# A change to a kernel

A Trainium2 kernel in Tile. Each change is traced through the code before it is run; then its result is given, and at the end why.

## The inputs

From the reference program:

~~~python
kernel_name = 'mk_hybrid_d1_jaxref_r8_c2da5f'
~~~

The reference program's inputs, by name, type and shape:

~~~text
L0_attn_a_x: float32 [16, 512, 128]
L0_attn_a_ln0_w: float32 [128]
L0_attn_a_ln0_b: float32 [128]
L0_attn_a_ln1_w: float32 [4, 128]
L0_attn_a_ln1_b: float32 [4, 128]
L0_attn_a_ln2_w: float32 [4, 128]
L0_attn_a_ln2_b: float32 [4, 128]
L0_attn_a_time_decay: float32 [4, 128]
L0_attn_a_time_first: float32 [4, 128]
L0_attn_a_tmk: float32 [4, 128]
L0_attn_a_tmv: float32 [4, 128]
L0_attn_a_tmr: float32 [4, 128]
L0_attn_a_Wk: float32 [4, 128, 128]
L0_attn_a_Wv: float32 [4, 128, 128]
L0_attn_a_Wr: float32 [4, 128, 128]
L0_attn_a_Wo: float32 [4, 128, 128]
L0_attn_a_cmk: float32 [4, 128]
L0_attn_a_cmr: float32 [4, 128]
L0_attn_a_Wck: float32 [4, 512, 128]
L0_attn_a_Wcv: float32 [4, 128, 512]
L0_attn_a_Wcr: float32 [4, 128, 128]
L0_attn_b_w_qkv: float32 [192, 128]
L0_attn_b_w_out: float32 [128, 64]
L0_attn_b_b_out: float32 [128]
L0_ffn_w_gate: float32 [352, 128]
L0_ffn_w_up: float32 [352, 128]
L0_ffn_w_down: float32 [128, 352]
~~~

## The kernel

This version passes the check below.

~~~python
from contextlib import ExitStack
import numpy as np
import concourse.bass as bass
import concourse.tile as tile
from concourse import mybir
from concourse._compat import with_exitstack
F32 = mybir.dt.float32
F32R = mybir.dt.float32r
BF16 = mybir.dt.bfloat16
I32 = mybir.dt.int32
AF = mybir.ActivationFunctionType
ALU = mybir.AluOpType
AX = mybir.AxisListType
P = 128
L = 4
NSEQ = 16
T = 512
NT = T // P
C = 128
FF = 512
NF = FF // P
DI = 64
I = 352
BLK = 16
EPS = 1e-5
NEG = -1e38
GS = 4
NG = NSEQ // GS
WK, WV, WR, WO, WCK, WCV, WCR = 0, 128, 256, 384, 512, 1024, 1536
WCOLS = 1664
V_LN1W, V_LN1B, V_LN2W, V_LN2B, V_TD, V_TF, V_TMK, V_TMV, V_TMR, V_CMK, V_CMR = range(11)
NV = 11
K_ID, K_TRI, K_ROWS, K_SEL = 0, 128, 256, 768
KCOLS = 769
SET_E = "natural_log_exp_and_others"
SET_S = "sigmoid_and_others"
SET_F = "silu_and_others"
C22 = float(2**22)
class Phases:
    def __init__(self, tc):
        self.tc, self.nc = tc, tc.nc
        self.members, self.load = [], None
    def begin(self, name):
        load = self.nc.scalar.preload_act_table_set(name)
        for m in self.members:
            self._after(load, m)
        self.members, self.load = [], load
    def _after(self, ins, prev):
        self.tc.add_manual_dep(
            ins.ins,
            prev.ins.name,
            mybir.DependencyInfo(mybir.DependencyClass.NoSync, mybir.DependencyReason.DATA),
            reason="table order",
        )
    def act(self, *a, **k):
        i = self.nc.scalar.activation(*a, **k)
        self._after(i, self.load)
        self.members.append(i)
        return i
@with_exitstack
def hybrid(ctx: ExitStack, tc: tile.TileContext, d):
    nc = tc.nc
    v, s, g, pe = nc.vector, nc.scalar, nc.gpsimd, nc.tensor
    ph = Phases(tc)
    cp = ctx.enter_context(tc.tile_pool(name="const", bufs=1))
    xp = ctx.enter_context(tc.tile_pool(name="x", bufs=1))
    sm = ctx.enter_context(tc.tile_pool(name="small", bufs=3))
    ps = ctx.enter_context(tc.tile_pool(name="ps", bufs=1, space=bass.MemoryType.PSUM))
    cst = cp.tile([P, KCOLS], F32, name="cst")
    nc.sync.dma_start(cst, d["cst"])
    ident = cst[:, K_ID:K_ID + P]
    vec = cp.tile([P, L * NV], F32, name="vec")
    nc.sync.dma_start(vec, d["vec"])
    x = []
    for q in range(NSEQ):
        x.append(xp.tile([P, NT, C], F32, name=f"x{q}"))
    xin = d["x"].rearrange("p (q t c) -> p q t c", q=NSEQ, t=NT)
    xout = d["out"].rearrange("p (q t c) -> p q t c", q=NSEQ, t=NT)
    rows = cp.tile([4, T], F32R, name="rows")
    v.tensor_copy(rows, cst[0:4, K_ROWS:K_ROWS + T])
    nhalf = cp.tile([P, 16], F32, name="nhalf")
    g.memset(nhalf, -0.5)
    wdec = cp.tile([P, L], F32, name="wdec")
    def col(l, k):
        return vec[:, l * NV + k:l * NV + k + 1]
    def trps(name):
        return ps.tile([P, T], F32, name=name, tag="tr", bufs=2)
    def mmps(name):
        return ps.tile([P, T], F32, name=name, tag="mm", bufs=2)
    def blps(name):
        return ps.tile([P, T], F32, name=name, tag="bl", bufs=2)
    def sgps(name):
        return ps.tile([P, T], F32, name=name, tag="sg", bufs=2)
    def stats(src, twice=False):
        n = len(src)
        st = sm.tile([P, n, 6], F32, name="st", tag="st")
        for i, t in enumerate(src):
            v.bn_stats(st[:, i, :], t)
        me, ve, mo, vo = (st[:, :, k] for k in (1, 2, 4, 5))
        w = sm.tile([P, 6, n], F32, name="stw", tag="stw")
        sm_, df, m2, rs, nm, r2 = (w[:, k, :] for k in range(6))
        g.tensor_tensor(df, me, mo, ALU.subtract)
        g.tensor_tensor(sm_, me, mo, ALU.add)
        g.tensor_tensor(m2, ve, vo, ALU.add)
        g.tensor_tensor(df, df, df, ALU.mult)
        g.tensor_scalar(m2, m2, 1.0 / C, 0.0 if twice else EPS, ALU.mult, ALU.add)
        g.tensor_scalar(df, df, 0.25, 0.0, ALU.mult, ALU.add)
        g.tensor_tensor(m2, m2, df, ALU.add)
        if twice:
            g.tensor_scalar(df, m2, 1.0, EPS, ALU.mult, ALU.add)
            g.tensor_tensor(r2, df, nhalf[:, :n], ALU.pow)
            g.tensor_tensor(m2, m2, r2, ALU.mult)
            g.tensor_tensor(m2, m2, r2, ALU.mult)
            g.tensor_scalar(m2, m2, 1.0, EPS, ALU.mult, ALU.add)
            g.tensor_tensor(rs, m2, nhalf[:, :n], ALU.pow)
            g.tensor_tensor(rs, rs, r2, ALU.mult)
            g.tensor_scalar(nm, sm_, -0.5, 0.0, ALU.mult, ALU.add)
            return rs, nm
        g.tensor_tensor(rs, m2, nhalf[:, :n], ALU.pow)
        g.tensor_tensor(nm, sm_, rs, ALU.mult)
        g.tensor_scalar(nm, nm, -0.5, 0.0, ALU.mult, ALU.add)
        return rs, nm
    def normalise(dst, src, rs, nm, k, eng):
        if eng == "act":
            s.activation(dst, src, AF.Identity, bias=nm[:, k:k + 1], scale=rs[:, k:k + 1])
        else:
            v.tensor_scalar(dst, src, rs[:, k:k + 1], nm[:, k:k + 1], ALU.mult, ALU.add)
    def norm_T(q, rs, nm, k0, pool, eng):
        n = pool.tile([P, NT, C], F32, name="n", tag="n", bufs=3)
        for t in range(NT):
            normalise(n[:, t, :], x[q][:, t, :], rs, nm, k0 + t, eng)
        tp = trps("ntr")
        for t in range(NT):
            pe.transpose(tp[:, t * P:(t + 1) * P], n[:, t, :], ident)
        return tp
    with ExitStack() as lx:
        wp = lx.enter_context(tc.tile_pool(name="lw", bufs=2))
        fp = lx.enter_context(tc.tile_pool(name="front", bufs=1))
        ep = lx.enter_context(tc.tile_pool(name="wkv", bufs=1))
        mp = lx.enter_context(tc.tile_pool(name="cm", bufs=2))
        lnb = cp.tile([P, 2, C], F32, name="lnb")
        nc.sync.dma_start(lnb[:, 0, :], d["ln0"][0:1, :].to_broadcast([P, C]))
        nc.sync.dma_start(lnb[:, 1, :], d["ln0"][1:2, :].to_broadcast([P, C]))
        W = {}
        def weights(l):
            raw = wp.tile([P, WCOLS], F32, name="raw", tag="raw")
            nc.sync.dma_start(raw, d["wts"][l])
            wf = wp.tile([P, 3, 2, 2, P], F32R, name="wf", tag="wf")
            b4 = wp.tile([P, 3, 4], F32, name="b4", tag="b4")
            sc = wp.tile([P, 16], F32, name="sc", tag="sc")
            w1, b1 = col(l, V_LN1W), col(l, V_LN1B)
            for j, (o, tm) in enumerate(((WK, V_TMK), (WV, V_TMV), (WR, V_TMR))):
                t1, t2 = sc[:, 4 * j:4 * j + 1], sc[:, 4 * j + 1:4 * j + 2]
                g.tensor_scalar(t1, col(l, tm), w1, 0.0, ALU.mult, ALU.add)
                g.tensor_tensor(t2, w1, t1, ALU.subtract)
                for m, t in enumerate((t1, t2)):
                    full = wp.tile([P, P], F32, name="wfull", tag="wfull")
                    v.tensor_scalar(full, raw[:, o:o + P], t, None, ALU.mult)
                    v.tensor_copy(wf[:, j, m, 0, :], full)
                    v.tensor_tensor(wf[:, j, m, 1, :], full, wf[:, j, m, 0, :], ALU.subtract)
                g.tensor_copy(b4[:, j, 0:1], b1)
                g.tensor_copy(b4[:, j, 1:2], b1)
                g.tensor_scalar(b4[:, j, 2:3], col(l, tm), -1.0, b1, ALU.add, ALU.mult)
                g.tensor_copy(b4[:, j, 3:4], b4[:, j, 2:3])
            bp = trps("bias")
            for j, o in enumerate((WK, WV, WR)):
                pe.matmul(bp[0:4, j * P:(j + 1) * P], lhsT=b4[:, j, :], rhs=raw[:, o:o + P], start=True, stop=True)
            bh = wp.tile([4, 3 * P], F32R, name="bh", tag="bh")
            br = wp.tile([4, 3 * P], F32R, name="br", tag="br")
            v.tensor_copy(bh, bp[0:4, 0:3 * P])
            v.scalar_tensor_tensor(br, bh, cst[0:4, K_SEL:K_SEL + 1], bp[0:4, 0:3 * P], ALU.mult, ALU.add)
            for j, m in enumerate((V_CMK, V_CMR)):
                g.tensor_scalar(sc[:, 12 + j:13 + j], col(l, m), -1.0, 1.0, ALU.mult, ALU.add)
            W[l] = (raw, wf, br, sc)
        def project(out, l, j, hi, lo):
            _, wf, br, _ = W[l]
            pe.matmul(out, lhsT=br[:, j * P:(j + 1) * P], rhs=rows, start=True, stop=False)
            for m in range(2):
                sl = slice(1 - m, 1 - m + T)
                pe.matmul(out, lhsT=wf[:, j, m, 0, :], rhs=hi[:, sl], start=False, stop=False)
                pe.matmul(out, lhsT=wf[:, j, m, 0, :], rhs=lo[:, sl], start=False, stop=False)
                pe.matmul(out, lhsT=wf[:, j, m, 1, :], rhs=hi[:, sl], start=False, stop=m == 1)
        F = {}
        def front_a(st_):
            l, gr = divmod(st_, NG)
            for pr in range(GS // 2):
                qs = [gr * GS + 2 * pr, gr * GS + 2 * pr + 1]
                rs, nm = stats([x[q][:, t, :] for q in qs for t in range(NT)])
                for i, q in enumerate(qs):
                    tp = norm_T(q, rs, nm, i * NT, fp, "act")
                    hi = fp.tile([P, T + 2], F32R, name="hi", tag="hi", bufs=6)
                    lo = fp.tile([P, T + 2], F32R, name="lo", tag="lo", bufs=6)
                    s.copy(hi[:, 0:1], zero)
                    s.copy(lo[:, 0:1], zero)
                    s.copy(hi[:, 1:T + 1], tp)
                    v.tensor_tensor(lo[:, 1:T + 1], tp, hi[:, 1:T + 1], ALU.subtract)
                    F[(st_, q)] = [hi, lo, None]
        def front_s(st_):
            l, gr = divmod(st_, NG)
            for q in range(gr * GS, gr * GS + GS):
                hi, lo, _ = F[(st_, q)]
                rp = sgps("r")
                project(rp, l, 2, hi, lo)
                sg = fp.tile([P, T], F32, name="sg", tag="sg", bufs=6)
                ph.act(sg, rp, AF.Sigmoid)
                F[(st_, q)][2] = sg
        def wkv(st_):
            l, gr = divmod(st_, NG)
            raw = W[l][0]
            wd, u = wdec[:, l:l + 1], col(l, V_TF)
            N = T
            for q in range(gr * GS, gr * GS + GS):
                hi, lo, sg = F.pop((st_, q))
                kp, vp = mmps("k"), mmps("v")
                project(kp, l, 0, hi, lo)
                project(vp, l, 1, hi, lo)
                def tl(nm_, w=N, bufs=2):
                    return ep.tile([P, w], F32, name=nm_, tag=nm_, bufs=bufs)
                pt = tl("pt", N + 1)
                g.memset(pt[:, 0:1], NEG)
                v.tensor_tensor_scan(pt[:, 1:N + 1], wd.to_broadcast([P, N]), kp, NEG, ALU.add, ALU.max)
                dn = tl("dn")
                v.tensor_tensor(dn, kp, pt[:, 0:N], ALU.subtract)
                e1b, e2b, e1 = tl("e1b"), tl("e2b"), tl("e1")
                v.tensor_scalar(e1b, dn, wd, 0.0, ALU.subtract, ALU.max)
                v.tensor_scalar(e2b, dn, wd, 0.0, ALU.subtract, ALU.min)
                v.tensor_scalar(e1, dn, u, 0.0, ALU.add, ALU.max)
                v.tensor_scalar(dn, dn, u, 0.0, ALU.add, ALU.min)
                e2 = dn
                ph.act(e2b, e2b, AF.Exp)
                ph.act(e1b, e1b, AF.Exp, scale=-1.0)
                ph.act(e1, e1, AF.Exp, scale=-1.0)
                ph.act(e2, e2, AF.Exp)
                kv = tl("kv")
                v.tensor_tensor(kv, e2b, vp, ALU.mult)
                a, b = tl("a", N + 1), tl("b", N + 1)
                g.memset(a[:, 0:1], 0.0)
                g.memset(b[:, 0:1], 0.0)
                v.tensor_tensor_scan(a[:, 1:N + 1], e1b, kv, 0.0, ALU.mult, ALU.add)
                v.tensor_tensor_scan(b[:, 1:N + 1], e1b, e2b, 0.0, ALU.mult, ALU.add)
                num, den = kv, e1b
                v.tensor_tensor(den, e1, b[:, 0:N], ALU.mult)
                v.tensor_tensor(den, den, e2, ALU.add)
                ph.act(den, den, AF.Ln)
                ph.act(den, den, AF.Exp, scale=-1.0)
                v.tensor_tensor(num, e1, a[:, 0:N], ALU.mult)
                v.tensor_tensor(e2, e2, vp, ALU.mult)
                v.tensor_tensor(num, num, e2, ALU.add)
                v.tensor_tensor(num, num, sg, ALU.mult)
                v.tensor_tensor(num, num, den, ALU.mult)
                op = trps("o")
                for t in range(NT):
                    pe.matmul(op[:, t * P:(t + 1) * P], lhsT=num[:, t * P:(t + 1) * P],
                              rhs=raw[:, WO:WO + P], start=True, stop=True)
                xf = x[q].rearrange("p t c -> p (t c)")
                v.tensor_tensor(xf, xf, op, ALU.add)
        M = {}
        def cm_front(st_):
            l, gr = divmod(st_, NG)
            raw, _, _, sc = W[l]
            for pr in range(GS // 2):
                qs = [gr * GS + 2 * pr, gr * GS + 2 * pr + 1]
                rs, nm = stats([x[q][:, t, :] for q in qs for t in range(NT)])
                for i, q in enumerate(qs):
                    tp = norm_T(q, rs, nm, i * NT, fp, "act")
                    h = mp.tile([P, T + 1], F32, name="h", tag="h", bufs=2)
                    g.memset(h[:, 0:1], 0.0)
                    s.activation(h[:, 1:T + 1], tp, AF.Identity, bias=col(l, V_LN2B), scale=col(l, V_LN2W))
                    df = mp.tile([P, T], F32, name="df", tag="df", bufs=4)
                    v.tensor_tensor(df, h[:, 0:T], h[:, 1:T + 1], ALU.subtract)
                    xk = mp.tile([P, T], F32, name="xk", tag="xk", bufs=7)
                    xr = df
                    v.scalar_tensor_tensor(xk, df, sc[:, 12:13], h[:, 1:T + 1], ALU.mult, ALU.add)
                    v.scalar_tensor_tensor(xr, df, sc[:, 13:14], h[:, 1:T + 1], ALU.mult, ALU.add)
                    M[(st_, q)] = [xk, xr, None]
        def cm_s(st_):
            l, gr = divmod(st_, NG)
            raw = W[l][0]
            for q in range(gr * GS, gr * GS + GS):
                xk, xr, _ = M[(st_, q)]
                cr = sgps("cr")
                for t in range(NT):
                    pe.matmul(cr[:, t * P:(t + 1) * P], lhsT=xr[:, t * P:(t + 1) * P],
                              rhs=raw[:, WCR:WCR + P], start=True, stop=True)
                sr = mp.tile([P, T], F32, name="sr", tag="sr", bufs=5)
                ph.act(sr, cr, AF.Sigmoid)
                M[(st_, q)][2] = sr
        def cm_bulk(st_):
            l, gr = divmod(st_, NG)
            raw = W[l][0]
            for q in range(gr * GS, gr * GS + GS):
                xk, xr, sr = M.pop((st_, q))
                kf = mp.tile([P, NF, T], F32, name="kf", tag="kf", bufs=2)
                for j in range(NF):
                    kp = blps("kf")
                    pe.matmul(kp, lhsT=raw[:, WCK + j * P:WCK + (j + 1) * P], rhs=xk, start=True, stop=True)
                    s.activation(kf[:, j, :], kp, AF.Relu)
                kff = kf.rearrange("p f t -> p (f t)")
                s.activation(kff, kff, AF.Square)
                op = blps("kv")
                for t in range(NT):
                    for j in range(NF):
                        pe.matmul(op[:, t * P:(t + 1) * P], lhsT=kf[:, j, t * P:(t + 1) * P],
                                  rhs=raw[:, WCV + j * P:WCV + (j + 1) * P], start=j == 0, stop=j == NF - 1)
                xf = x[q].rearrange("p t c -> p (t c)")
                v.tensor_tensor(sr, sr, op, ALU.mult)
                v.tensor_tensor(xf, xf, sr, ALU.add)
                if l == L - 1:
                    xo = mp.tile([P, T], F32, name="xo", tag="xo", bufs=1)
                    nc.sync.dma_start(xo, d["x"][:, q * T:(q + 1) * T])
                    v.tensor_tensor(xf, xf, xo, ALU.add)
        zero = cp.tile([P, 1], F32, name="zero")
        g.memset(zero, 0.0)
        for gr in range(NG):
            for q in range(gr * GS, gr * GS + GS):
                xi = fp.tile([P, NT, C], F32, name="xi", tag="xi", bufs=2)
                nc.sync.dma_start(xi, d["x"][:, q * T:(q + 1) * T].rearrange("p (t c) -> p t c", c=C))
                rs, nm = stats([xi[:, t, :] for t in range(NT)], twice=True)
                for t in range(NT):
                    v.scalar_tensor_tensor(x[q][:, t, :], xi[:, t, :], nm[:, t:t + 1], lnb[:, 0, :], ALU.add, ALU.mult)
                    v.scalar_tensor_tensor(x[q][:, t, :], x[q][:, t, :], rs[:, t:t + 1], lnb[:, 1, :], ALU.mult, ALU.add)
            if gr == 0:
                ph.begin(SET_E)
                tdv = vec.rearrange("p (l k) -> p l k", k=NV)[:, :, V_TD]
                v.tensor_scalar(wdec, tdv, 88.0, None, ALU.min)
                ph.act(wdec, wdec, AF.Exp)
                v.tensor_scalar(wdec, wdec, -1.0, None, ALU.mult)
                weights(0)
                front_a(0)
                ph.begin(SET_S)
                front_s(0)
        NS = L * NG
        for st_ in range(NS + 2):
            if st_ < NS:
                ph.begin(SET_E)
                wkv(st_)
            if st_ % NG == 1 and st_ // NG + 1 < L:
                weights(st_ // NG + 1)
            if 1 <= st_ <= NS:
                cm_front(st_ - 1)
            if st_ + 1 < NS:
                front_a(st_ + 1)
            if st_ <= NS:
                ph.begin(SET_S)
            if 1 <= st_ <= NS:
                cm_s(st_ - 1)
            if st_ + 1 < NS:
                front_s(st_ + 1)
            if st_ >= 2:
                cm_bulk(st_ - 2)
    with ExitStack() as lx:
        wp = lx.enter_context(tc.tile_pool(name="fw", bufs=1))
        fp = lx.enter_context(tc.tile_pool(name="ffn", bufs=2))
        ap_ = lx.enter_context(tc.tile_pool(name="att", bufs=2))
        def quant(dst, src, np_, nb, pool, tag):
            n = nb * BLK
            s3 = src.rearrange("p (b k) -> p b k", k=BLK)
            sc = sm.tile([P, 2, nb], F32, name="qs", tag=tag + "s", bufs=2)
            am, rc = sc[0:np_, 0, :], sc[0:np_, 1, :]
            v.tensor_reduce(am, s3, AX.X, ALU.max, apply_absolute_value=True)
            v.tensor_scalar(am, am, 1.0 / 6.0, 1e-12, ALU.mult, ALU.max)
            v.reciprocal(rc, am)
            v.tensor_scalar(rc, rc, 1.0 - 1.5 * 2.0**-23, None, ALU.mult)
            y = pool.tile([P, n], F32, name="qy", tag=tag + "y")[0:np_]
            z = pool.tile([P, n], F32, name="qz", tag=tag + "z")[0:np_]
            y3 = y.rearrange("p (b k) -> p b k", k=BLK)
            v.tensor_tensor(y3, s3, rc.unsqueeze(2).to_broadcast([np_, nb, BLK]), ALU.mult)
            s.activation(z, y, AF.Abs, scale=C22)
            v.tensor_scalar(z, z, 1.25 * C22, None, ALU.max)
            v.tensor_tensor(y, z, y, ALU.subtract)
            v.tensor_tensor(y, z, y, ALU.subtract)
            v.tensor_tensor(dst.rearrange("p (b k) -> p b k", k=BLK), y3,
                            am.unsqueeze(2).to_broadcast([np_, nb, BLK]), ALU.mult)
        CH = [(0, 128), (128, 128), (256, 96)]
        wgu = wp.tile([P, 2, I], F32, name="wgu")
        wdn = wp.tile([P, 3, C], F32, name="wdn")
        for j, nm_ in enumerate(("wg", "wu")):
            for c0, cn in CH:
                wr = wp.tile([P, C], F32, name="wr", tag="wr")
                nc.sync.dma_start(wr[0:cn], d[nm_][c0:c0 + cn, :])
                quant(wr[0:cn], wr[0:cn], cn, C // BLK, wp, "w")
                tp = trps("wtr")
                pe.transpose(tp[:, 0:cn], wr[0:cn], ident[0:cn, 0:cn])
                v.tensor_copy(wgu[:, j, c0:c0 + cn], tp[:, 0:cn])
        wr = wp.tile([P, I], F32, name="wr2")
        nc.sync.dma_start(wr, d["wd"])
        quant(wr, wr, P, I // BLK, wp, "v")
        for j, (c0, cn) in enumerate(CH):
            tp = trps("wtr")
            pe.transpose(tp[0:cn, 0:C], wr[:, c0:c0 + cn], ident)
            v.tensor_copy(wdn[0:cn, j, :], tp[0:cn, 0:C])
        wa = wp.tile([P, 3 * DI], F32, name="wa")
        nc.sync.dma_start(wa, d["wqkv"])
        wo = wp.tile([DI + 1, C + 1], F32, name="wo")
        v.memset(wo[0:DI, C:C + 1], 0.0)
        v.memset(wo[DI:DI + 1, C:C + 1], 1.0)
        nc.sync.dma_start(wo[:, 0:C], d["wob"])
        triB = wp.tile([P, P], BF16, name="triB")
        v.tensor_copy(triB, cst[:, K_TRI:K_TRI + P])
        idB = wp.tile([P, P], BF16, name="idB")
        v.tensor_copy(idB, ident)
        def ffn(q, last):
            rs, nm = stats([x[q][:, t, :] for t in range(NT)])
            n = fp.tile([P, T], F32, name="fn", tag="fn")
            for t in range(NT):
                normalise(n[:, t * C:(t + 1) * C], x[q][:, t, :], rs, nm, t, "act")
            quant(n, n, P, T // BLK, fp, "x")
            tp = trps("ftr")
            for t in range(NT):
                pe.transpose(tp[:, t * P:(t + 1) * P], n[:, t * C:(t + 1) * C], ident)
            xt = fp.tile([P, T], F32, name="fxt", tag="fxt")
            s.copy(xt, tp)
            h = fp.tile([P, NT, I], F32, name="fh", tag="fh")
            for t in range(NT):
                gp, up = mmps("fg"), blps("fu")
                pe.matmul(gp[:, 0:I], lhsT=xt[:, t * P:(t + 1) * P], rhs=wgu[:, 0, :], start=True, stop=True)
                pe.matmul(up[:, 0:I], lhsT=xt[:, t * P:(t + 1) * P], rhs=wgu[:, 1, :], start=True, stop=True)
                ph.act(h[:, t, :], gp[:, 0:I], AF.Silu)
                v.tensor_tensor(h[:, t, :], h[:, t, :], up[:, 0:I], ALU.mult)
            hf = h.rearrange("p t i -> p (t i)")
            quant(hf, hf, P, NT * I // BLK, fp, "h")
            ht = fp.tile([P, 3, T], F32, name="fht", tag="fht")
            for j, (c0, cn) in enumerate(CH):
                tp = trps("htr")
                for t in range(NT):
                    pe.transpose(tp[0:cn, t * P:(t + 1) * P], h[:, t, c0:c0 + cn], ident)
                s.copy(ht[0:cn, j, :], tp[0:cn, :])
            op = sgps("fo")
            for t in range(NT):
                for j, (c0, cn) in enumerate(CH):
                    pe.matmul(op[:, t * P:(t + 1) * P], lhsT=ht[0:cn, j, t * P:(t + 1) * P], rhs=wdn[0:cn, j, :],
                              start=j == 0, stop=j == 2)
            xf = x[q].rearrange("p t c -> p (t c)")
            v.tensor_tensor(xf, xf, op, ALU.add)
            if last:
                nc.sync.dma_start(d["out"][:, q * T:(q + 1) * T], xf)
        def attn(q):
            rs, nm = stats([x[q][:, t, :] for t in range(NT)])
            tp = norm_T(q, rs, nm, 0, ap_, "act")
            nT = ap_.tile([P, T], F32, name="nT", tag="nT")
            s.copy(nT, tp)
            qk = ap_.tile([DI, 2, T], F32, name="qk", tag="qk")
            for j in range(2):
                qp = mmps("qk")
                pe.matmul(qp[0:DI, :], lhsT=wa[:, j * DI:(j + 1) * DI], rhs=nT, start=True, stop=True)
                s.copy(qk[:, j, :], qp[0:DI, :])
            vp = mmps("v")
            for t in range(NT):
                pe.matmul(vp[:, t * DI:(t + 1) * DI], lhsT=nT[:, t * P:(t + 1) * P], rhs=wa[:, 2 * DI:3 * DI],
                          start=True, stop=True)
            va = ap_.tile([P, NT, DI + 1], F32, name="va", tag="va")
            g.memset(va[:, :, DI:DI + 1], 1.0)
            s.copy(va[:, :, 0:DI], vp[:, 0:NT * DI].rearrange("p (t e) -> p t e", e=DI))
            mx = sm.tile([P, NT], F32, name="mx", tag="mx")
            pr = ap_.tile([P, NT, T], F32, name="pr", tag="pr")
            for t in range(NT):
                w = (t + 1) * P
                sp = mmps("sc")
                pe.matmul(sp[:, 0:w], lhsT=qk[:, 0, t * P:(t + 1) * P], rhs=qk[:, 1, 0:w], start=True, stop=False)
                pe.matmul(sp[:, t * P:w], lhsT=idB, rhs=triB, start=False, stop=True)
                v.tensor_reduce(mx[:, t:t + 1], sp[:, 0:w], AX.X, ALU.max)
                v.tensor_scalar(mx[:, t:t + 1], mx[:, t:t + 1], -(DI ** -0.5), None, ALU.mult)
                ph.act(pr[:, t, 0:w], sp[:, 0:w], AF.Exp, bias=mx[:, t:t + 1], scale=DI ** -0.5)
            pT = ap_.tile([P, NT, T], F32, name="pT", tag="pT")
            for j in range(NT):
                tp = trps("ptr")
                for t in range(j, NT):
                    pe.transpose(tp[:, t * P:(t + 1) * P], pr[:, t, j * P:(j + 1) * P], ident)
                s.copy(pT[:, j, j * P:T], tp[:, j * P:T])
            op = sgps("ao")
            for j in range(NT):
                pe.matmul(op[0:DI + 1, j * P:T], lhsT=va[:, j, :], rhs=pT[:, j, j * P:T], start=j == 0, stop=j == NT - 1)
            oT = ap_.tile([DI + 1, T], F32, name="oT", tag="oT")
            s.copy(oT, op[0:DI + 1, :])
            rc = sm.tile([P, NT], F32, name="rc", tag="rc")
            for t in range(NT):
                yp = mmps("y")
                pe.matmul(yp[:, 0:C + 1], lhsT=oT[:, t * P:(t + 1) * P], rhs=wo, start=True, stop=True)
                v.reciprocal(rc[:, t:t + 1], yp[:, C:C + 1])
                v.scalar_tensor_tensor(x[q][:, t, :], yp[:, 0:C], rc[:, t:t + 1], x[q][:, t, :], ALU.mult, ALU.add)
        ph.begin(SET_F)
        for q in range(NSEQ):
            ffn(q, False)
        ph.begin(SET_E)
        for q in range(NSEQ):
            attn(q)
        ph.begin(SET_F)
        for q in range(NSEQ):
            ffn(q, True)
def _layout(i):
    a = {k: np.asarray(x) for k, x in i.items()}
    pa, pb, pf = "L0_attn_a_", "L0_attn_b_", "L0_ffn_"
    f = np.float32
    o = {}
    o["x"] = np.ascontiguousarray(a[pa + "x"].reshape(NSEQ * NT, P, C).transpose(1, 0, 2).reshape(P, NSEQ * T))
    tr = lambda w: w.transpose(0, 2, 1)
    wcv = tr(a[pa + "Wcv"]).reshape(L, NF, P, C).transpose(0, 2, 1, 3).reshape(L, P, NF * C)
    o["wts"] = np.ascontiguousarray(np.concatenate(
        [tr(a[pa + "Wk"]), tr(a[pa + "Wv"]), tr(a[pa + "Wr"]), tr(a[pa + "Wo"]), tr(a[pa + "Wck"]), wcv,
         tr(a[pa + "Wcr"])], axis=2))
    names = ["ln1_w", "ln1_b", "ln2_w", "ln2_b", "time_decay", "time_first", "tmk", "tmv", "tmr", "cmk", "cmr"]
    o["vec"] = np.ascontiguousarray(np.stack([a[pa + n] for n in names], axis=1).transpose(2, 0, 1).reshape(P, L * NV))
    o["ln0"] = np.stack([a[pa + "ln0_w"], a[pa + "ln0_b"]])
    o["wqkv"] = np.ascontiguousarray(a[pb + "w_qkv"].T)
    o["wob"] = np.ascontiguousarray(np.concatenate([a[pb + "w_out"].T, a[pb + "b_out"][None]], axis=0))
    o["wg"], o["wu"], o["wd"] = (np.ascontiguousarray(a[pf + n]) for n in ("w_gate", "w_up", "w_down"))
    cst = np.zeros((P, KCOLS), f)
    cst[:, K_ID:K_ID + P] = np.eye(P, dtype=f)
    cst[:, K_TRI:K_TRI + P] = np.where(np.arange(P)[:, None] >= np.arange(P)[None], 0.0, -1e30)
    cst[0:2, K_ROWS:K_ROWS + T] = 1.0
    cst[2:4, K_ROWS] = 1.0
    cst[1, K_SEL] = cst[3, K_SEL] = -1.0
    o["cst"] = cst
    return o
def kernel(**inputs):
    import concourse.bacc as _bacc
    from concourse.bass_utils import run_bass_kernel_spmd as _run
    arrays = _layout(inputs)
    nc = _bacc.Bacc("TRN2", target_bir_lowering=False, num_devices=1)
    d = {}
    for name, a in arrays.items():
        d[name] = nc.dram_tensor(f"in_{name}", a.shape, mybir.dt.from_np(a.dtype), kind="ExternalInput").ap()
    d["out"] = nc.dram_tensor("out_x", (P, NSEQ * T), F32, kind="ExternalOutput").ap()
    with tile.TileContext(nc) as tc:
        hybrid(tc, d)
    r = _run(nc, [{f"in_{k}": a for k, a in arrays.items()}], core_ids=[0])
    out = np.asarray(r.results[0]["out_x"])
    return np.ascontiguousarray(out.reshape(P, NSEQ * NT, C).transpose(1, 0, 2).reshape(NSEQ, T, C))
~~~

## The check

Each version is built for the chip and then run in the instruction-level simulator with its race detector on. The run must end, and the outputs must be finite and agree with the reference within bounds. A version can fail by a data race, a semaphore race, a deadlock, NaN or inf, wrong values, a read of memory that it has not written, or a refusal by the build. The simulator fills memory that was never written with NaN and refuses most reads of bytes that still belong to an earlier tile. Tile gives a tile its slot at its first write; tiles of one tag take their slots in the order in which the code first writes them, while other ready work may be reordered; a deadlock over slots is found when the kernel is built.

## Change 1, to the kernel above

~~~diff
--- before.py
+++ after.py
@@ -181,17 +181,16 @@
                 pe.matmul(out, lhsT=wf[:, j, m, 0, :], rhs=lo[:, sl], start=False, stop=False)
                 pe.matmul(out, lhsT=wf[:, j, m, 1, :], rhs=hi[:, sl], start=False, stop=m == 1)
         F = {}
-        def front_a(st_):
+        def front_a(st_, q):
             l, gr = divmod(st_, NG)
-            for pr in range(GS // 2):
-                qs = [gr * GS + 2 * pr, gr * GS + 2 * pr + 1]
-                rs, nm = stats([x[q][:, t, :] for q in qs for t in range(NT)])
-                for i, q in enumerate(qs):
-                    tp = norm_T(q, rs, nm, i * NT, fp, "act")
+            rs, nm = stats([x[q][:, t, :] for t in range(NT)])
+            if 1:
+                if 1:
+                    tp = norm_T(q, rs, nm, 0, fp, "act")
                     hi = fp.tile([P, T + 2], F32R, name="hi", tag="hi", bufs=6)
                     lo = fp.tile([P, T + 2], F32R, name="lo", tag="lo", bufs=6)
-                    s.copy(hi[:, 0:1], zero)
-                    s.copy(lo[:, 0:1], zero)
+                    g.memset(hi[:, 0:1], 0.0)
+                    g.memset(lo[:, 0:1], 0.0)
                     s.copy(hi[:, 1:T + 1], tp)
                     v.tensor_tensor(lo[:, 1:T + 1], tp, hi[:, 1:T + 1], ALU.subtract)
                     F[(st_, q)] = [hi, lo, None]
@@ -204,12 +203,12 @@
                 sg = fp.tile([P, T], F32, name="sg", tag="sg", bufs=6)
                 ph.act(sg, rp, AF.Sigmoid)
                 F[(st_, q)][2] = sg
-        def wkv(st_):
+        def wkv(st_, q):
             l, gr = divmod(st_, NG)
             raw = W[l][0]
             wd, u = wdec[:, l:l + 1], col(l, V_TF)
             N = T
-            for q in range(gr * GS, gr * GS + GS):
+            if 1:
                 hi, lo, sg = F.pop((st_, q))
                 kp, vp = mmps("k"), mmps("v")
                 project(kp, l, 0, hi, lo)
@@ -255,14 +254,13 @@
                 xf = x[q].rearrange("p t c -> p (t c)")
                 v.tensor_tensor(xf, xf, op, ALU.add)
         M = {}
-        def cm_front(st_):
+        def cm_front(st_, q):
             l, gr = divmod(st_, NG)
             raw, _, _, sc = W[l]
-            for pr in range(GS // 2):
-                qs = [gr * GS + 2 * pr, gr * GS + 2 * pr + 1]
-                rs, nm = stats([x[q][:, t, :] for q in qs for t in range(NT)])
-                for i, q in enumerate(qs):
-                    tp = norm_T(q, rs, nm, i * NT, fp, "act")
+            rs, nm = stats([x[q][:, t, :] for t in range(NT)])
+            if 1:
+                if 1:
+                    tp = norm_T(q, rs, nm, 0, fp, "act")
                     h = mp.tile([P, T + 1], F32, name="h", tag="h", bufs=2)
                     g.memset(h[:, 0:1], 0.0)
                     s.activation(h[:, 1:T + 1], tp, AF.Identity, bias=col(l, V_LN2B), scale=col(l, V_LN2W))
@@ -285,10 +283,10 @@
                 sr = mp.tile([P, T], F32, name="sr", tag="sr", bufs=5)
                 ph.act(sr, cr, AF.Sigmoid)
                 M[(st_, q)][2] = sr
-        def cm_bulk(st_):
+        def cm_bulk(st_, q):
             l, gr = divmod(st_, NG)
             raw = W[l][0]
-            for q in range(gr * GS, gr * GS + GS):
+            if 1:
                 xk, xr, sr = M.pop((st_, q))
                 kf = mp.tile([P, NF, T], F32, name="kf", tag="kf", bufs=2)
                 for j in range(NF):
@@ -304,54 +302,58 @@
                                   rhs=raw[:, WCV + j * P:WCV + (j + 1) * P], start=j == 0, stop=j == NF - 1)
                 xf = x[q].rearrange("p t c -> p (t c)")
                 v.tensor_tensor(sr, sr, op, ALU.mult)
-                v.tensor_tensor(xf, xf, sr, ALU.add)
+                g.dma_start(xf, sr, accum_op=ALU.add)
                 if l == L - 1:
-                    xo = mp.tile([P, T], F32, name="xo", tag="xo", bufs=1)
-                    nc.sync.dma_start(xo, d["x"][:, q * T:(q + 1) * T])
-                    v.tensor_tensor(xf, xf, xo, ALU.add)
+                    g.dma_start(xf, d["x"][:, q * T:(q + 1) * T], accum_op=ALU.add)
         zero = cp.tile([P, 1], F32, name="zero")
         g.memset(zero, 0.0)
-        for gr in range(NG):
-            for q in range(gr * GS, gr * GS + GS):
-                xi = fp.tile([P, NT, C], F32, name="xi", tag="xi", bufs=2)
-                nc.sync.dma_start(xi, d["x"][:, q * T:(q + 1) * T].rearrange("p (t c) -> p t c", c=C))
-                rs, nm = stats([xi[:, t, :] for t in range(NT)], twice=True)
-                for t in range(NT):
-                    v.scalar_tensor_tensor(x[q][:, t, :], xi[:, t, :], nm[:, t:t + 1], lnb[:, 0, :], ALU.add, ALU.mult)
-                    v.scalar_tensor_tensor(x[q][:, t, :], x[q][:, t, :], rs[:, t:t + 1], lnb[:, 1, :], ALU.mult, ALU.add)
-            if gr == 0:
-                ph.begin(SET_E)
-                tdv = vec.rearrange("p (l k) -> p l k", k=NV)[:, :, V_TD]
-                v.tensor_scalar(wdec, tdv, 88.0, None, ALU.min)
-                ph.act(wdec, wdec, AF.Exp)
-                v.tensor_scalar(wdec, wdec, -1.0, None, ALU.mult)
-                weights(0)
-                front_a(0)
-                ph.begin(SET_S)
-                front_s(0)
+        def ln0(q):
+            xi = fp.tile([P, NT, C], F32, name="xi", tag="xi", bufs=2)
+            nc.sync.dma_start(xi, d["x"][:, q * T:(q + 1) * T].rearrange("p (t c) -> p t c", c=C))
+            rs, nm = stats([xi[:, t, :] for t in range(NT)], twice=True)
+            for t in range(NT):
+                v.scalar_tensor_tensor(x[q][:, t, :], xi[:, t, :], nm[:, t:t + 1], lnb[:, 0, :], ALU.add, ALU.mult)
+                v.scalar_tensor_tensor(x[q][:, t, :], x[q][:, t, :], rs[:, t:t + 1], lnb[:, 1, :], ALU.mult, ALU.add)
+        ph.begin(SET_E)
+        tdv = vec.rearrange("p (l k) -> p l k", k=NV)[:, :, V_TD]
+        v.tensor_scalar(wdec, tdv, 88.0, None, ALU.min)
+        ph.act(wdec, wdec, AF.Exp)
+        v.tensor_scalar(wdec, wdec, -1.0, None, ALU.mult)
+        weights(0)
+        for i in range(GS):
+            ln0(i)
+            front_a(0, i)
+        ph.begin(SET_S)
+        front_s(0)
         NS = L * NG
         for st_ in range(NS + 2):
             if st_ < NS:
                 ph.begin(SET_E)
-                wkv(st_)
-            if st_ % NG == 1 and st_ // NG + 1 < L:
-                weights(st_ // NG + 1)
-            if 1 <= st_ <= NS:
-                cm_front(st_ - 1)
-            if st_ + 1 < NS:
-                front_a(st_ + 1)
+            for i in range(GS):
+                if 1 <= st_ + 1 < NG:
+                    ln0((st_ + 1) * GS + i)
+                if st_ < NS:
+                    wkv(st_, st_ % NG * GS + i)
+                if st_ + 1 < NS:
+                    front_a(st_ + 1, (st_ + 1) % NG * GS + i)
+                if 1 <= st_ <= NS:
+                    cm_front(st_ - 1, (st_ - 1) % NG * GS + i)
+                if st_ >= 2:
+                    cm_bulk(st_ - 2, (st_ - 2) % NG * GS + i)
+                if st_ % NG == 1 and st_ // NG + 1 < L and i == 1:
+                    weights(st_ // NG + 1)
             if st_ <= NS:
                 ph.begin(SET_S)
             if 1 <= st_ <= NS:
                 cm_s(st_ - 1)
             if st_ + 1 < NS:
                 front_s(st_ + 1)
-            if st_ >= 2:
-                cm_bulk(st_ - 2)
     with ExitStack() as lx:
         wp = lx.enter_context(tc.tile_pool(name="fw", bufs=1))
         fp = lx.enter_context(tc.tile_pool(name="ffn", bufs=2))
         ap_ = lx.enter_context(tc.tile_pool(name="att", bufs=2))
+        nk = wp.tile([P, 1], F32, name="nk")
+        g.memset(nk, -1.25 * C22)
         def quant(dst, src, np_, nb, pool, tag):
             n = nb * BLK
             s3 = src.rearrange("p (b k) -> p b k", k=BLK)
@@ -366,9 +368,9 @@
             y3 = y.rearrange("p (b k) -> p b k", k=BLK)
             v.tensor_tensor(y3, s3, rc.unsqueeze(2).to_broadcast([np_, nb, BLK]), ALU.mult)
             s.activation(z, y, AF.Abs, scale=C22)
-            v.tensor_scalar(z, z, 1.25 * C22, None, ALU.max)
-            v.tensor_tensor(y, z, y, ALU.subtract)
-            v.tensor_tensor(y, z, y, ALU.subtract)
+            s.activation(z, z, AF.Relu, bias=nk[0:np_])
+            v.scalar_tensor_tensor(y, z, 1.25 * C22, y, ALU.add, ALU.subtract)
+            v.scalar_tensor_tensor(y, z, 1.25 * C22, y, ALU.add, ALU.subtract)
             v.tensor_tensor(dst.rearrange("p (b k) -> p b k", k=BLK), y3,
                             am.unsqueeze(2).to_broadcast([np_, nb, BLK]), ALU.mult)
         CH = [(0, 128), (128, 128), (256, 96)]
@@ -399,33 +401,38 @@
         v.tensor_copy(triB, cst[:, K_TRI:K_TRI + P])
         idB = wp.tile([P, P], BF16, name="idB")
         v.tensor_copy(idB, ident)
-        def ffn(q, last):
+        H = {}
+        def ffn_a(q):
             rs, nm = stats([x[q][:, t, :] for t in range(NT)])
             n = fp.tile([P, T], F32, name="fn", tag="fn")
             for t in range(NT):
                 normalise(n[:, t * C:(t + 1) * C], x[q][:, t, :], rs, nm, t, "act")
             quant(n, n, P, T // BLK, fp, "x")
-            tp = trps("ftr")
+            tp = ps.tile([P, T], F32, name="ftr", tag="sg", bufs=2)
             for t in range(NT):
                 pe.transpose(tp[:, t * P:(t + 1) * P], n[:, t * C:(t + 1) * C], ident)
             xt = fp.tile([P, T], F32, name="fxt", tag="fxt")
             s.copy(xt, tp)
-            h = fp.tile([P, NT, I], F32, name="fh", tag="fh")
-            for t in range(NT):
-                gp, up = mmps("fg"), blps("fu")
+            h = fp.tile([P, NT, I], F32, name="fh", tag="fh", bufs=6)
+            for t in range(NT):
+                gp, up = mmps("fg"), mmps("fu")
                 pe.matmul(gp[:, 0:I], lhsT=xt[:, t * P:(t + 1) * P], rhs=wgu[:, 0, :], start=True, stop=True)
                 pe.matmul(up[:, 0:I], lhsT=xt[:, t * P:(t + 1) * P], rhs=wgu[:, 1, :], start=True, stop=True)
                 ph.act(h[:, t, :], gp[:, 0:I], AF.Silu)
                 v.tensor_tensor(h[:, t, :], h[:, t, :], up[:, 0:I], ALU.mult)
-            hf = h.rearrange("p t i -> p (t i)")
+            H[q] = h
+        def ffn_b(q):
+            hf = H[q].rearrange("p t i -> p (t i)")
             quant(hf, hf, P, NT * I // BLK, fp, "h")
+        def ffn_c(q, last):
+            h = H.pop(q)
             ht = fp.tile([P, 3, T], F32, name="fht", tag="fht")
             for j, (c0, cn) in enumerate(CH):
                 tp = trps("htr")
                 for t in range(NT):
                     pe.transpose(tp[0:cn, t * P:(t + 1) * P], h[:, t, c0:c0 + cn], ident)
                 s.copy(ht[0:cn, j, :], tp[0:cn, :])
-            op = sgps("fo")
+            op = blps("fo")
             for t in range(NT):
                 for j, (c0, cn) in enumerate(CH):
                     pe.matmul(op[:, t * P:(t + 1) * P], lhsT=ht[0:cn, j, t * P:(t + 1) * P], rhs=wdn[0:cn, j, :],
@@ -478,15 +485,22 @@
                 pe.matmul(yp[:, 0:C + 1], lhsT=oT[:, t * P:(t + 1) * P], rhs=wo, start=True, stop=True)
                 v.reciprocal(rc[:, t:t + 1], yp[:, C:C + 1])
                 v.scalar_tensor_tensor(x[q][:, t, :], yp[:, 0:C], rc[:, t:t + 1], x[q][:, t, :], ALU.mult, ALU.add)
-        ph.begin(SET_F)
-        for q in range(NSEQ):
-            ffn(q, False)
-        ph.begin(SET_E)
-        for q in range(NSEQ):
-            attn(q)
-        ph.begin(SET_F)
-        for q in range(NSEQ):
-            ffn(q, True)
+        for k in range(2 * NG + 1):
+            fs = range(k % NG * GS, k % NG * GS + GS) if k < 2 * NG else []
+            at = range((k - 1) * GS, k * GS) if 1 <= k <= NG else []
+            if fs:
+                ph.begin(SET_F)
+                for q in fs:
+                    ffn_a(q)
+            if at:
+                ph.begin(SET_E)
+            for i in range(GS):
+                if fs:
+                    ffn_b(fs[i])
+                if at:
+                    attn(at[i])
+                if fs:
+                    ffn_c(fs[i], k >= NG)
 def _layout(i):
     a = {k: np.asarray(x) for k, x in i.items()}
     pa, pb, pf = "L0_attn_a_", "L0_attn_b_", "L0_ffn_"
~~~

### Trace

**Step 1. The hunks, in order.**
- `front_a(st_, q)`: one sequence per call, `stats` with n = 4; column 0 of the F32R tiles `hi` and `lo` now comes from `g.memset` instead of `s.copy`.
- `wkv`, `cm_front`, `cm_bulk`: one sequence per call; tags unchanged.
- `cm_bulk`: residual adds become `g.dma_start(..., accum_op=ALU.add)` into `xf`; tag `xo` removed.
- `ln0(q)` split out; the main loop interleaves `ln0`, `wkv`, `front_a`, `cm_front`, `cm_bulk`, `weights` per `i`.
- `nk` [P,1] added; `quant` swaps the max for a ScalarE Relu and two `scalar_tensor_tensor`.
- `ffn` split into a, b, c; `fh` bufs 2 to 6; PSUM tags `ftr` to sg, `fu` to mm, `fo` to bl.
- Tail loop over k = 0..8 interleaves ffn and attn.

**Step 2. The memset into float32r.** `g.memset(hi[:, 0:1], 0.0)` writes an SBUF tile from GpSimd, a legal memory for that engine. The tile is `F32R` and feeds `rhs=hi[:, sl]` with `sl` = 0..512 for m = 1, so column 0 is read and is written first. Is a float32r memset output accepted? The Trainium skill does not say. The question stays open as a possible refusal. `zero` is now unused.

**Step 3. Tags `hi`, `lo` (6 slots).** The prologue writes 4. At st_ = 0, i = 0, `wkv(0,0)` is the last reader of one pair and `front_a(1,4)` writes the fifth. Each trip frees one and takes one, so at most 5 are needed of 6.

**Step 4. Tag `sg` in `fp` (6 slots).** Four come from `front_s(0)`; all four are read by `num, sg` in the loop of st_ = 0, before `front_s(1)` writes four more. Peak 4.

**Step 5. Tags `xk` (7), `df` (4), `sr` (5).** At st_ = 1 `cm_front(0, ·)` writes 4 `xk`. At st_ = 2 each trip writes one, then `cm_bulk(0, ·)` reads one last: peak 5. `df` is last read in `cm_s(st_-1)` of the same step: 4 of 4, and the next step's first `df` follows those matmuls. `sr` of stage 0 is written at the end of st_ = 1 and consumed by the DMAs of st_ = 2 before `cm_s(1)` writes more: 4, with one spare. No slot cycle forms.

**Step 6. Tag `raw`, `sc` (2 slots).** `weights(1)` runs at st_ = 1. `weights(2)` runs at st_ = 5, i = 1, and needs layer 0's slot. The last reader of layer 0's `raw` is `cm_bulk(3, q)` at st_ = 5 for q = 12..15, and q = 14, 15 are written after `weights(2)` in the code. Is that a cycle? The passing order also places `weights(2)` before all of `cm_bulk(3)`, which only shows that deferral exists, so the dependencies are followed. `cm_bulk(3,14)` needs `xk`, `sr` (from st_ = 4), `kf` and `bl` slots, none behind `weights(2)`.

**Step 7. The `tr` tag behind `weights(2)`.** `bp = trps("bias")` is first written by a matmul reading the new `raw`. Tiles of one tag are first written in code order, so every later `tr` tile waits on it: `wkv(5,6)`'s `o`, and the `ntr` tiles of `front_a(6,10)` and `cm_front(4,2)`. `cm_bulk` uses only `blps`, so it takes no `tr` tile. Does it wait on those instructions through another tag? In trip i = 2 `cm_bulk(3,14)` shares `kf` and `bl` only with other `cm_bulk` calls; its Relu and Square use `s.activation`, outside `ph`. Its DMA into `x[14]` follows `cm_front(3,14)` of st_ = 4. So q = 14, 15 complete, `raw` frees, and `bp` proceeds. `sc` of layer 0 was last read at st_ = 4. `weights(3)` at st_ = 9 has the same shape against `cm_bulk(7)`. No cycle.

**Step 8. Order on `x[q]`.** `ln0(4..7)` at st_ = 0 precedes `front_a(1, 4+i)` in the same trip; st_ = 2 covers 12..15; the condition stops at st_ = 3. `front_a(4, 0)` at st_ = 3 reads `x[0]` after `cm_bulk(0,0)` at st_ = 2. In one step the groups are st_, st_+1, st_−1, st_−2 mod 4: all four distinct. Last: `cm_bulk(15)` at st_ = 17.

**Step 9. Accumulating DMAs.** The Trainium skill, "DMA: Bandwidth & Descriptors", allows accumulation only from GpSimd, the queue used, and warns that another write landing during an accumulate is lost. For l = 3 two such DMAs hit one `xf`. Both name the tile `x[q]` as destination, so Tile places a completion wait between them and before the next `bn_stats`. Dtypes are F32 on both sides; rows are 2048 bytes on 128 partitions.

**Step 10. The new `quant` arithmetic.** Old: z = max(a, K), with a = |y|·2^22, K = 1.25·2^22, then y = z − (z − y), rounding at the ulp of z. New: z' = relu(a − K), then (z' + K) − y twice. For a ≤ K, z' = 0 and z' + K = K. For K < a ≤ 2K the subtraction is exact. Above 2K, a is under 6·2^22 with ulp 1 or 2; K = 5242880 is a multiple of both, and a − K is smaller than a and a multiple of its ulp, so it is exact. z' + K returns a exactly. The results match the old ones bit for bit if Relu passes values unchanged; the Trainium skill, "ScalarE: Activation LUTs", gives relu a 1 ULP budget and places it in every set. `nk` is written before the first `quant`, and `nk[0:np_]` starts at partition 0.

**Step 11. Tail schedule.** k = 0..3: first ffn on groups 0..3; k = 1..4: attn on groups 0..3; k = 4..7: last ffn on groups 0..3. At k = 4 ffn reads group 0 (attn done at k = 1) and attn group 3 (ffn done at k = 3). k = 8 is empty. `fh` holds 4 of 6 until `ffn_c`. `gp` and `up` take both mm slots, and both are released by Silu and the multiply. PSUM stays at 4 tags × 2 banks.

**Step 12. SBUF in the tail, bytes per partition.** x 32768; const about 6500. `ffn`: fn 4096, xy and xz 8192, fxt 4096, fh 6 × 5632 = 33792, hy and hz 22528, fht 12288: 84992. `att`: n 6144, nT 4096, qk 8192, va 2112, pr 16384, pT 16384, oT 4096: 57408. `fw` about 12000; small under 2000. Total about 195700, or 191 KiB. The Trainium skill, "SBUF — State Buffer", gives about 208 KiB usable, so it fits. The first phase loses 2 KiB.

**Step 13. Weighing.** Slots, ordering, arithmetic and space close on printed lines. Two new accesses remain: the accumulating DMA into `xf`, ordered through the tile it names, and the memset into `hi[:, 0:1]`, which no line closes. `hi = fp.tile([P, T + 2], F32R, ...)` is a matmul operand whose every other writer is a converting copy or subtract, and the memset is the one producer of a new kind. A refusal there would come at build time, before any run. No other fault was found, so the forecast is a refusal at that memset, with a pass the next most likely result.

Verdict before the run: the build refuses it (chance of passing: 42 in 100).

### Result

The version was refused by the build.

~~~text
AssertionError: memset: ap has dtype dt.float32r, which MEMSET cannot write (the compiler back end fails NEFF generation with NCC_IXCG864, an ISA check); memset a float32 bitcast of the access pattern instead, ap.bitcast(dt.float32), which fills it with the constant's float32 bits (a float32r matmul truncates the low 12 mantissa bits of whatever the tile holds)
  line 539, in kernel: hybrid(tc, d)
  line 325, in hybrid: front_a(0, i)
  line 192, in front_a: g.memset(hi[:, 0:1], 0.0)
~~~

## Trying a fix

Steps 2 and 13 named this fault: line 192, `g.memset(hi[:, 0:1], 0.0)` in `front_a(0, i)`, has a dt.float32r output, which MEMSET cannot write (NCC_IXCG864). The `lo` memset repeats the slip. A float32 bitcast supplies the writable type; truncating zero changes nothing.

~~~diff
--- before.py
+++ after.py
@@ -190,6 +190,6 @@
                     hi = fp.tile([P, T + 2], F32R, name="hi", tag="hi", bufs=6)
                     lo = fp.tile([P, T + 2], F32R, name="lo", tag="lo", bufs=6)
-                    g.memset(hi[:, 0:1], 0.0)
-                    g.memset(lo[:, 0:1], 0.0)
+                    g.memset(hi[:, 0:1].bitcast(F32), 0.0)
+                    g.memset(lo[:, 0:1].bitcast(F32), 0.0)
                     s.copy(hi[:, 1:T + 1], tp)
                     v.tensor_tensor(lo[:, 1:T + 1], tp, hi[:, 1:T + 1], ALU.subtract)
~~~

Both memsets now write float32 zeros to the same four bytes per partition, and the other printed memsets already have F32 tiles. No slot or space is added. The remaining risks are a check on the producer of a float32r operand, and whatever the early refusal hid, above all the two accumulating DMAs into one `xf` for the last layer. The slot and arithmetic counts otherwise hold, so a pass is more likely. Chance of passing: 72 in 100.

The patched version passed the check.

The pass confirms that the float32 view of column 0 is accepted for `hi` and `lo` and that nothing hidden behind the refusal failed the check; the patched version was not run on a chip. The patch cures the fault: both memsets stay on GpSimd, and no part of the change is given up. The earlier `s.copy` from `zero` was another place to mend, at the price of that part.

## Why change 1 failed

The rule comes from the message: the access pattern that a memset writes must not have the dtype float32r, whatever the constant is, and the builder checks this while the kernel is traced. A float32 bitcast of the same bytes is accepted, so the tile itself may be float32r. Before the change, column 0 of `hi` and `lo` came from `s.copy` with the `F32` tile `zero` as source, and the memsets, such as `g.memset(pt[:, 0:1], NEG)`, wrote `F32` tiles.

On a chip. The build refuses this version, so no program exists and nothing reaches a chip.

The trace in hindsight. Steps 2 and 13 decided it. Step 2 named the right line but left legality open, so the verdict was an inference by elimination; the message supplies the rule.

Step 10 recounts correctly: 2K = 2.5·2^22, the ulp there is 1 below 2^24 and 2 above, and its bit-for-bit claim needs exact Relu, which it stated. Step 13 also holds on the writers: the other writer of `hi` is `s.copy`, and that of `lo` is the subtract.

Step 12 is false in "small under 2000": the scale tiles `qs` take 128 + 384 + 512 + 1408 = 2432 bytes, `st` and `stw` 576, `mx` and `rc` 192, 3200 in all. The total becomes about 192 KiB, which still fits.

The patched version's pass bears out, for the check, what steps 3 to 12 conclude: no slot deadlock, no race reported at the accumulating DMAs, values within bounds, enough space.

To carry over. For each `memset` that a change adds, read the dtype of the access pattern it writes, which is that of the tile's declaration unless a bitcast changes it: the builder refuses float32r and accepts a float32 bitcast of the same bytes.
